# Cross-attention followed by a routed top-2 mixture-of-experts feed-forward layer

A Trainium2 kernel in raw Bass, and a series of changes to it. Each change is traced through the code, then its result is given.

The kernel runs an attention stage, routes each token to two of eight experts, and runs the expert layers over blocks of 128 gathered rows. SP streams the expert weights as 32 quarters of `QW` columns through the six slots of `stage` (quarters 6 to 11 have homes in `late`). ACT and Pool make the high parts `w_hi`, and the Vector engine and Pool subtract them into the low parts `w_lo`, counted by `lo_dve` and `lo_pool`, whose targets `low_done` computes. For most blocks Pool gathers token rows from `x_table`, PE transposes and multiplies, the Vector engine copies the result into `ysb`, and Pool scatters it to `y_table`. The first eight blocks are unrolled and the rest run in pairs; semaphore counts order every hand-over, and SP reads `y_table` back for the final sums.

## The inputs

The reference program's inputs, by name, type and shape:

~~~text
x: float32 [4, 256, 256]
ctx_1024: float32 [4, 256, 128]
g_xattn: float32 [1]
g_ffn: float32 [1]
L0_xattn_Wq: float32 [128, 128]
L0_xattn_bq: float32 [128]
L0_xattn_Wk: float32 [128, 128]
L0_xattn_bk: float32 [128]
L0_ffn_rw1: float32 [256, 128]
L0_ffn_rw2: float32 [128, 8]
L0_ffn_w1: float32 [8, 256, 1024]
L0_ffn_b1: float32 [8, 1024]
L0_ffn_w2: float32 [8, 1024, 256]
L0_ffn_b2: float32 [8, 256]
~~~

## The kernel

This version passes the check below. Parts that the changes do not touch are left out, as marked.

~~~python
import concourse.bass as bass
from concourse import mybir
from contextlib import ExitStack
P = 128
B, L, D = 4, 256, 256
C = 128
TOK = B * L
T = TOK // P
N_EXP, HID, TOPK = 8, 1024, 2
DC = D // P
HC = HID // P
RH = 128
EPS = 1e-5
BLOCKS = (TOPK * TOK + N_EXP + N_EXP * (P - 1)) // P
SLOTS = 1 << (BLOCKS * P - 1).bit_length()
ROWS_X = 1 + TOK + N_EXP
ZERO_TOKEN = 1 + TOK
SECOND = 2 * TOK
ROWS_Y = SECOND + TOK + 1
SKIP = 8 * TOK
QPE = 4
QUARTERS = QPE * N_EXP
QW = D * HID // P // 2
RING = 6
PIECE = 256
CAT = 2 * N_EXP + 1
PARTS_A, PARTS_B = (0, 0, 0, 1, 1, 2), (0, 1, 2, 0, 1, 0)
KCAT = len(PARTS_A) * CAT
BIG = 1e30
FIRST = 2 * C + 4
C_ID, C_UP, C_IOTA = 0, P, 2 * P
C_DESC = 3 * P
C_LT = C_DESC + N_EXP
C_THR = C_LT + N_EXP * (N_EXP + 1)
C_BLK = C_THR + N_EXP
C_TOK = C_BLK + BLOCKS
C_DUM = C_TOK + TOPK * T
C_END = C_DUM + N_EXP
C_TILE = C_END + N_EXP
C_PART = C_TILE + T
C_ALL = C_PART + 3
def flamingo_moe_kernel(nc, x, x_turned, ctx_turned, first, rw1, rw2, w1, b1_turned, w2, b2, consts, out):
    F32, F16, BF16, I32 = mybir.dt.float32, mybir.dt.float16, mybir.dt.bfloat16, mybir.dt.int32
    ALU = mybir.AluOpType
    ACT = mybir.ActivationFunctionType
    X = mybir.AxisListType.X
    ctx = ExitStack()
    with ctx:
        def sb(name, shape, dt):
            return ctx.enter_context(nc.sbuf_tensor(name, shape, dt))
        def sem(name):
            return ctx.enter_context(nc.semaphore(name))
        x_table = nc.dram_tensor("x_table", [ROWS_X, 2 * D], F16, kind="Internal").ap()
        y_table = nc.dram_tensor("y_table", [ROWS_Y, D], F32, kind="Internal").ap()
        w_table = nc.dram_tensor("w_table", [P * TOPK * T, 1], F32, kind="Internal").ap()
# ... lines 56 to 63 left out
        FIRST_LATE_HOME = 24
        def staged(q):
            return late[q - RING] if RING <= q < 2 * RING else stage[:, q % RING, :]
        w1_words = [w[:, :, :].bitcast(mybir.dt.int32).rearrange("p (e q) n -> p e (q n)", q=QPE) for w in (w_hi, w_lo)]
        FETCH_SLOT = QUARTERS % RING
# ... lines 69 to 121 left out
        TE = T * N_EXP
# ... lines 123 to 135 left out
        REST = BLOCKS - N_EXP
# ... lines 137 to 162 left out
        cb_split = cb_wide[:, 0:D]
        cat_split = lnx_flat[:, 4 * D:4 * D + T * KCAT // 2].bitcast(BF16).rearrange("p (t e) -> p t e", t=T)
        zeros = lnx_flat[:, 7 * D:8 * D]
        owner = prob[:, :, :, :].rearrange("p a b n -> p (a b n)").bitcast(F16).rearrange("p (u t n) -> p u t n", u=2, t=T)
        last_token = sb("last_token", [P, 2], F32)
        last_row = sb("last_row", [P, 2], I32)
        last_f = sb("last_f", [P, 2], F32)
        last_i = sb("last_i", [P, 4, 2], I32)
        w_slot = sb("w_slot", [P, 2], F32)
        xg = probT[:, :, :, :].rearrange("p a b n -> p (a b n)").bitcast(F16).rearrange(
            "p (u n) -> p u n", u=4)
        xT = cfT[:, 0:2 * D].bitcast(F16).rearrange("p (u n) -> p u n", u=2)
        h_hi = cf[:, :, :].rearrange("p t n -> p (t n)").bitcast(F16).rearrange(
            "p (u c n) -> p u c n", u=2, c=HC)
        h_lo = lnT[:, :, :, :].rearrange("p a b n -> p (a b n)").bitcast(BF16).rearrange(
            "p (u c n) -> p u c n", u=2, c=HC)
        ysb = lnx_flat[:, 0:4 * D].rearrange("p (u n) -> p u n", u=4)
        yw_hi = [ysb[:, 2 + u, 0:P].bitcast(F16) for u in range(2)]
        yw_lo = [ysb[:, 2 + u, P:D].bitcast(BF16) for u in range(2)]
        bank = [ctx.enter_context(nc.psum_tensor(f"bank{i}", [P, 512], F32)) for i in range(8)]
        tokens_p = bank[1][:, L:L + T]
        dlg = bank[3][:, 0:TE].rearrange("p (t e) -> p t e", t=T)
        scratch = bank[6]
        lg2, sc, dlg2 = [scratch[:, TE * n:TE * n + TE].rearrange("p (t e) -> p t e", t=T) for n in range(3)]
        at = 3 * TE
        pick = scratch[:, at:at + TOPK * T].rearrange("p (k t) -> p k t", k=TOPK)
        slot, r_i = [scratch[:, at + n * TOPK * T:at + (n + 1) * TOPK * T].bitcast(I32) for n in (1, 2)]
        r_f = scratch[:, at + 3 * TOPK * T:at + 4 * TOPK * T]
        second = scratch[:, 4 * TE:5 * TE].rearrange("p (t e) -> p t e", t=T)
        sprod = scratch[:, 6 * TE:8 * TE].rearrange("p (k t e) -> p k t e", k=TOPK, t=T)
        aside = [bank[2 + u][:, 2 * P:4 * P] for u in range(2)]
        tile_of = [aside[u][:, 0:T] for u in range(2)]
        ident = cst[:, C_ID:C_ID + P]
        desc = cst[:, C_DESC:C_DESC + N_EXP]
        lt = cst[:, C_LT:C_LT + N_EXP * (N_EXP + 1)].rearrange("p (a b) -> p a b", a=N_EXP)
# ... lines 198 to 210 left out
        in_late = [sem(f"in_late{r}") for r in range(RING)]
        hi_ready, lo_pool, lo_dve = sem("hi_ready"), sem("lo_pool"), sem("lo_dve")
        v_step = sem("v_step")
        small_ready, zero_ready, zero_sent = sem("small_ready"), sem("zero_ready"), sem("zero_sent")
        filler_ready = sem("filler_ready")
        var_ready, std_ready = sem("var_ready"), sem("std_ready")
        tg_ready = sem("tg_ready")
        q_done, k_done, q_ready, k_ready = sem("q_done"), sem("k_done"), sem("q_ready"), sem("k_ready")
        energy, max_ready, exp_ready, prob_ready = sem("energy"), sem("max_ready"), sem("exp_ready"), sem("prob_ready")
        tr_p, probT_ready = sem("tr_p"), sem("probT_ready")
        mixed, x2_ready, xn_ready = sem("mixed"), sem("x2_ready"), sem("xn_ready")
        tr_xn, xnT_ready, xnT_v, rh_done, rh_ready, logits = sem("tr_xn"), sem("xnT_ready"), sem("xnT_v"), sem("rh_done"), sem("rh_ready"), sem("logits")
        high_ready, split_ready = sem("high_ready"), sem("split_ready")
        table_sent = [sem("table_sent0"), sem("table_sent1")]
        choice_ready, counted, onehot_ready, rest_ready, codes_done, index_ready, eb_ready = [
            sem(n) for n in ("choice_ready", "counted", "onehot_ready", "rest_ready", "codes_done", "index_ready",
                             "eb_ready")]
        yidx_ready = sem("yidx_ready")
        elg_ready, hh_ready, hi_pool = sem("elg_ready"), sem("hh_ready"), sem("hi_pool")
        w1_fetched = [sem("w1_fetched0"), sem("w1_fetched1")]
        gcol_ready, ycol_ready = sem("gcol_ready"), sem("ycol_ready")
        gathered = [sem(f"gathered{s}") for s in range(4)]
        used_ready = sem("used_ready")
        scattered = [sem(f"scattered{s}") for s in range(4)]
        tr_x, xT_ready, h_done, gelu_done, h_ready, y_done, y_ready = [
            sem(n) for n in ("tr_x", "xT_ready", "h_done", "gelu_done", "h_ready", "y_done", "y_ready")]
        tr_cat, catT_ready, cat_ready, cat_split_ready, cb_ready, in_cb, out_ready, out_sent = [
            sem(n) for n in ("tr_cat", "catT_ready", "cat_ready", "cat_split_ready", "cb_ready", "in_cb", "out_ready",
                             "out_sent")]
        wk_ready, place_ready = sem("wk_ready"), sem("place_ready")
        weights_sent, row_ready, zeros_ready, zeros_sent, in_w_slot, owner_ready = [
            sem(n) for n in ("weights_sent", "row_ready", "zeros_ready", "zeros_sent", "in_w_slot", "owner_ready")]
        high_y, low_y = [[sem(f"{n}_y{u}") for u in range(2)] for n in ("high", "low")]
        first_scaled, first_added, both_added, all_added = [
            sem(n) for n in ("first_scaled", "first_added", "both_added", "all_added")]
        in_y = [[sem(f"in_y{k}_{q}") for q in range(T // 2)] for k in range(TOPK)]
        DVE_QUARTERS = (4, 5, 10, 11, 12, 13, 15, 17, 18, 19, 20, 22, 24, 25, 26, 28, 29, 30, 31)
        POOL_HIGHS = (0, 1, 2, 3, 7)
        def loaded_w(q):
            if RING <= q < 2 * RING:
                return in_late[q - RING], 16
            return in_w[q % RING], 16 * (q // RING + (q < RING))
        def homes_free(engine, q):
            if q >= FIRST_LATE_HOME:
                wait_weights(engine, 2 * RING - 1)
        def high_done(q):
            mine = [k for k in range(q + 1) if (k in POOL_HIGHS) == (q in POOL_HIGHS)]
            return (hi_pool if q in POOL_HIGHS else hi_ready), len(mine)
        def by_dve(q):
            return q in DVE_QUARTERS
        def low_done(q):
            mine = [k for k in range(max(q, 7) + 1 if q in (6, 7) else q + 1) if by_dve(k) == by_dve(q)]
            return (lo_dve if by_dve(q) else lo_pool), len(mine)
        def wait_weights(engine, q):
            for dve in (False, True):
                mine = [k for k in range(q + 1) if by_dve(k) == dve]
                if mine:
                    engine.wait_ge(*low_done(mine[-1]))
        FIRST_DEV, SECOND_DEV = (1, 3), (2, 4, 5, 6)
        JN = BLOCKS // 2
        LEAST = (TOPK * TOK + N_EXP + P - 1) // P
        LEAST_LAST, LEAST_ODD = (LEAST - 1) // 2, LEAST // 2
        def count(engine, col, least, most):
            return engine.value_load(used_i[0:1, col:col + 1], min_val=0, max_val=most - least) + least
        def last_pair(engine):
            return count(engine, 0, LEAST_LAST, JN - 1)
        def odd_blocks(engine):
            return count(engine, 1, LEAST_ODD, JN)
        def used_blocks(engine):
            return count(engine, 2, LEAST, BLOCKS)
        OUT_BANK = (2, 3, 6, 7)
        FOUR = 4
        NS = N_EXP
        JS = NS // 2
        def static(i):
            return isinstance(i, int) and i < NS
        def xg_slot(i, u):
            return i % 4 if static(i) else u
        Y_SLOT = (0, 1, 2, 3, 2, 3, 0, 1)
        def y_slot(i, u):
            return Y_SLOT[i] if static(i) else u
        def scattered_by(i, u):
            if static(i):
                return scattered[Y_SLOT[i]], 16 * (i // 4 + 1)
            return scattered[u], 8 * (i - u) - 16
        def slot_free(engine, i, u):
            if not static(i):
                engine.wait_ge(scattered[u], 8 * (i - u) - 32)
            elif i >= 4:
                engine.wait_ge(scattered[Y_SLOT[i]], 16)
        def tokens_in(i, u):
            if static(i):
                return gathered[i % 4], 16 * (i // 4 + 1)
            return gathered[u], 8 * (i - u) - 16
        block = ctx.enter_context(nc.Block())
        @block.sync
        def _(sp):
            def load_x(h):
                sp.dma_start(xs[:, 4 * h:4 * h + 4, :],
                             x[2 * h:2 * h + 2, :, :].rearrange("b (p j) n -> p b j n", p=P)).then_inc(in_x[h], 16)
            def load_xT(h):
                dst = lnT[:, :, :, :].rearrange("p a b n -> p (a b n)") if h == 0 else lnx_flat[:, 4 * D:8 * D]
                sp.dma_start(dst, x_turned[:, 4 * D * h:4 * D * h + 4 * D]).then_inc(in_xT[h], 16)
# ... lines 314 to 317 left out
            for q in range(QUARTERS):
                if q >= 2 * RING:
                    before = q - RING if q >= 3 * RING else q - 2 * RING
                    sp.wait_ge(*high_done(before))
                    sp.wait_ge(*low_done(before))
                if q == 18:
# ... lines 324 to 341 left out
            def fetch_w1(j, u):
# ... lines 343 to 345 left out
                for h in range(2):
                    sp.dma_start(w1f[:, u, h, :].bitcast(I32).unsqueeze(1),
                                 w1_words[h][:, bass.ds(e, 1), 0:QW]).then_inc(w1_fetched[u], 16)
            sp.wait_ge(eb_ready, 1)
            wait_weights(sp, QUARTERS - 3)
# ... lines 351 to 374 left out
            sp.wait_ge(zeros_sent, 32)
            sp.wait_ge(scattered[0], 16 * jl - 32)
            sp.wait_ge(scattered[1], 16 * odd - 48)
            for k, q in [(k, q) for k in range(TOPK) for q in range(T // 2)]:
                r0 = 1 + k * SECOND + 2 * q * P
                sp.dma_start((y_in, y_in2)[k][:, 2 * q:2 * q + 2, :],
                             y_table[r0:r0 + 2 * P, :].rearrange("(p t) n -> p t n", p=P)).then_inc(in_y[k][q], 16)
            for q in range(T // 2):
                sp.wait_ge(out_ready, q + 1)
                sp.dma_start(out.rearrange("b (p j) n -> p b j n", p=P)[:, q, :, :],
                             y_in[:, 2 * q:2 * q + 2, :]).then_inc(out_sent, 16)
            sp.wait_ge(out_sent, 16 * (T // 2))
        @block.gpsimd
        def _(pool):
            wait = pool.wait_ge
            def pieces(q, a, b):
                wait(*high_done(q))
                homes_free(pool, q)
                for n in range(a, b, PIECE):
                    last = nc.gpsimd.tensor_tensor(out=w_lo[:, q, n:n + PIECE], in0=staged(q)[:, n:n + PIECE],
                                                   in1=w_hi[:, q, n:n + PIECE], op=ALU.subtract)
                if b == QW:
                    last.then_inc(lo_pool, 1)
            def lows(a, b):
                for q in range(a, b):
                    if by_dve(q):
                        continue
                    pieces(q, 0, QW)
            def own(a, b):
                for q in range(a, b):
                    wait(*loaded_w(q))
                    nc.gpsimd.tensor_copy(w_hi[:, q, :], staged(q)).then_inc(hi_pool, 1)
                    lows(q, q + 1)
            def token_low(b):
                wait(high_ready, b + 1)
                hi_p, lo_p = split[b][:, :, 0:D], split[b][:, :, D:2 * D].bitcast(BF16)
                nc.gpsimd.tensor_tensor(out=lo_p, in0=lnx[:, 2 * b:2 * b + 2, :], in1=hi_p,
                                        op=ALU.subtract).then_inc(split_ready, 1)
            def hold(n):
                nc.gpsimd.tensor_tensor(out=held[:, n:n + 1], in0=cst[:, 0:1], in1=cst[:, 0:1], op=ALU.add)
            def gather(i, u):
                s = xg_slot(i, u)
                if static(i):
                    rows = gidx[:, i:i + 1]
                else:
                    nc.gpsimd.tensor_copy(gcol[:, s:s + 1], gidx[:, bass.ds(i, 1)]).then_inc(gcol_ready, 1)
                    wait(gcol_ready, i - NS + 1)
                    hold(NS + 2 + u)
                    rows = gcol[:, s:s + 1]
                nc.gpsimd.indirect_dma_start(
                    out=xg[:, s, :], out_offset=None, in_=x_table,
                    in_offset=bass.IndirectOffsetOnAxis(ap=rows, axis=0)).then_inc(gathered[s], 16)
            def refill(i, u, freed, landed):
                wait(tr_x, freed + 1)
                wait(gathered[xg_slot(i, u)], landed)
                gather(i, u)
            def put(i, u):
                slot_free(pool, i, u)
                if static(i):
                    rows = yidx[:, i:i + 1]
                else:
                    nc.gpsimd.tensor_copy(ycol[:, u:u + 1], yidx[:, bass.ds(i, 1)]).then_inc(ycol_ready, 1)
                    wait(ycol_ready, i - NS + 1)
                    rows = ycol[:, u:u + 1]
                wait(y_ready, i + 1)
                hold(i if static(i) else NS + u)
                nc.gpsimd.indirect_dma_start(
                    out=y_table, out_offset=bass.IndirectOffsetOnAxis(ap=rows, axis=0),
                    in_=ysb[:, y_slot(i, u), :], in_offset=None, bounds_check=ROWS_Y - 1,
                    oob_is_err=False).then_inc(scattered[y_slot(i, u)], 16)
            wait(in_cst, 16)
            nc.gpsimd.tensor_copy(ident16[:, :], ident)
            nc.gpsimd.tensor_copy(identb[:, :], ident)
            nc.gpsimd.tensor_copy(upper16[:, :], cst[:, C_UP:C_UP + P])
            nc.gpsimd.tensor_copy(iota16[:, :], cst[:, C_IOTA:C_IOTA + P])
            nc.gpsimd.tensor_copy(dumb[:, :], dcode).then_inc(small_ready, 1)
            own(0, 4)
            token_low(0)
            own(7, 8)
            token_low(1)
            pieces(6, 0, PIECE)
            token_low(2)
            token_low(3)
            pieces(6, PIECE, QW)
            lows(8, 10)
            wait(index_ready, 1)
            wait(zero_sent, 32)
            for u in range(2):
                wait(table_sent[u], 32)
            for i in range(3):
                gather(i, i % 2)
            lows(14, 15)
            gather(3, 1)
            refill(4, 0, 0, 16)
            refill(5, 1, 1, 16)
            refill(6, 0, 2, 16)
            lows(16, 17)
            wait(yidx_ready, 1)
            put(0, 0)
            refill(7, 1, 3, 16)
            lows(21, 22)
            put(1, 1)
            lows(23, 24)
            put(2, 0)
            put(3, 1)
            wait(index_ready, 2)
            refill(NS, 0, 4, 32)
            refill(NS + 1, 1, 5, 32)
            lows(27, 28)
            put(4, 0)
            put(5, 1)
            def pair(j):
                for u in range(2):
                    refill(2 * j + 2 + u, u, 2 * j + u, 16 * (j - 1))
                    put(2 * j - 2 + u, u)
            pool.wait_ge(used_ready, 1)
            jl, odd, used = last_pair(pool), odd_blocks(pool), used_blocks(pool)
            pair(JS)
            nc.gpsimd.memset(zeros, 0.0).then_inc(zeros_ready, 1)
            for u, b in ((0, 2 * jl), (1, 2 * odd - 1)):
                nc.gpsimd.tensor_copy(last_row[:, u:u + 1], yidx[:, bass.ds(b, 1)]).then_inc(row_ready, 1)
            pair(JS + 1)
            pair(JS + 2)
            wait(zeros_ready, 1)
            wait(row_ready, 2)
            for u in range(2):
                nc.gpsimd.indirect_dma_start(
                    out=y_table, out_offset=bass.IndirectOffsetOnAxis(ap=last_row[:, u:u + 1], axis=0),
                    in_=zeros, in_offset=None, bounds_check=ROWS_Y - 1, oob_is_err=False).then_inc(zeros_sent, 16)
            pair(JS + 3)
            wait(weights_sent, 16)
            wait(place_ready, 1)
            for u in range(2):
                nc.gpsimd.indirect_dma_start(
                    out=w_slot[:, u:u + 1], out_offset=None, in_=w_table,
                    in_offset=bass.IndirectOffsetOnAxis(ap=last_i[:, 0, u:u + 1], axis=0)).then_inc(in_w_slot, 16)
            with pool.Fori(JS + 4, JN - 1) as j:
                with pool.If(j < jl):
                    pair(j)
# ... lines 514 to 516 left out
            for q in range(T // 2):
                wait(first_scaled, q + 1)
                nc.gpsimd.tensor_tensor(out=y_in[:, 2 * q:2 * q + 2, :], in0=y_in[:, 2 * q:2 * q + 2, :],
                                        in1=xs[:, 2 * q:2 * q + 2, :], op=ALU.add).then_inc(first_added, 1)
        @block.scalar
        def _(act):
            for h in range(2):
                act.dma_start(cfT[:, 512 * h:512 * h + 512], ctx_turned[:, 512 * h:512 * h + 512]).then_inc(in_ctx[h], 16)
            def high(a, b):
                for q in range(a, b):
                    act.wait_ge(*loaded_w(q))
                    homes_free(act, q)
                    nc.scalar.activation(w_hi[:, q, :], staged(q), ACT.Copy).then_inc(hi_ready, 1)
            act.wait_ge(zero_ready, 1)
            act.dma_start(x_table[0:1, :], zrow[0:1, :]).then_inc(zero_sent, 16)
# ... lines 532 to 541 left out
            def exps(b):
                act.wait_ge(max_ready, b + 1)
                for j in range(2):
                    nc.scalar.activation(prob_of[b][:, j, :], bank[e_bank[b]][:, L * j:L * j + L], ACT.Exp, bias=nmax[:, 2 * b + j:2 * b + j + 1],
                                         accum_out=rsum[:, 2 * b + j:2 * b + j + 1]).then_inc(exp_ready, 1)
            def probT_copy(b):
                act.wait_ge(tr_p, b + 1)
                if b >= 2:
                    act.wait_ge(mixed, b - 1)
                nc.scalar.activation(probT[:, b % 2, :, :], bank[e_bank[b]][:, :].rearrange("p (c n) -> p c n", c=2),
                                     ACT.Copy).then_inc(probT_ready, 1)
            def xnT_copy(b):
                act.wait_ge(tr_xn, b + 1)
                if b >= 2:
                    act.wait_ge(rh_done, b - 1)
                nc.scalar.activation(xnT[:, b % 2, :, :], bank[e_bank[b]][:, :].rearrange("p (c n) -> p c n", c=2),
                                     ACT.Copy).then_inc(xnT_ready, 1)
            def router_gelu(b):
                act.wait_ge(rh_done, b + 1)
                if b == 3:
                    act.wait_ge(logits, 1)
                nc.scalar.activation(rh[:, b % 3, :], bank[3 + b][:, 0:L], ACT.Gelu).then_inc(rh_ready, 1)
            def token_high(b):
                act.wait_ge(xn_ready, 2 * b + 2)
                if b >= 2:
                    act.wait_ge(mixed, b + 1)
                nc.scalar.activation(split[b][:, :, 0:D], lnx[:, 2 * b:2 * b + 2, :], ACT.Copy).then_inc(high_ready, 1)
            def send(b):
                act.wait_ge(split_ready, b + 1)
                act.dma_start(x_table[1 + L * b:1 + L * b + L, :].rearrange("(p j) n -> p j n", p=P),
                              split[b][:, :, :]).then_inc(table_sent[b % 2], 16)
            def deviation(n, out, var):
                act.wait_ge(var_ready, max(n, 3) if n > 1 else 1)
                nc.scalar.activation(out, var, ACT.Sqrt, bias=eps[:, :]).then_inc(std_ready, 1)
            def second_deviation(b):
                deviation(SECOND_DEV[b], rstd2[:, 2 * b:2 * b + 2], mv2[:, 2 * b:2 * b + 2, 1])
# ... lines 578 to 645 left out
            def catT_copies():
                act.wait_ge(tr_cat, 1)
                for h in range(2):
                    nc.scalar.activation(catT[:, 4 * P * h:4 * P * (h + 1)], aside[h].bitcast(BF16)[0:KCAT, :],
                                         ACT.Copy).then_inc(catT_ready, 1)
# ... lines 651 to 662 left out
            def high_of_y(i, u):
                act.wait_ge(y_done, i + 1)
                act.wait_ge(in_w_slot, 32)
                act.wait_ge(scattered[2 + u], 32)
                nc.scalar.activation(yw_hi[u], bank[4 + u][:, 0:D], ACT.Copy, scale=w_slot[:, u:u + 1]).then_inc(high_y[u], 1)
            def scale_first(q):
                act.wait_ge(in_y[0][q], 16)
                for t in (2 * q, 2 * q + 1):
                    last = nc.scalar.activation(y_in[:, t, :], y_in[:, t, :], ACT.Copy, scale=wk[:, 0, t:t + 1])
                last.then_inc(first_scaled, 1)
# ... lines 673 to 685 left out
        def _(dve):
            steps = [0]
            def step(ins):
                steps[0] += 1
                ins.then_inc(v_step, 1)
                dve.wait_ge(v_step, steps[0])
            def low(q):
                dve.wait_ge(*high_done(q))
                homes_free(dve, q)
                nc.vector.tensor_tensor(out=w_lo[:, q, :], in0=staged(q), in1=w_hi[:, q, :],
                                        op=ALU.subtract).then_inc(lo_dve, 1)
            nc.vector.memset(filler, 1.0).then_inc(filler_ready, 1)
            nc.vector.memset(eps[:, :], EPS)
# ... lines 699 to 707 left out
            def maxima(b):
                dve.wait_ge(energy, b + 1)
                nc.vector.tensor_reduce(out=nmax[:, 2 * b:2 * b + 2],
                                        in_=bank[e_bank[b]][:, :].rearrange("p (j n) -> p j n", j=2),
                                        axis=X, op=ALU.max, negate=True).then_inc(max_ready, 1)
            def shares(b):
                dve.wait_ge(exp_ready, 2 * b + 2)
# ... lines 715 to 720 left out
            def stats(t0, t1):
                for t in range(t0, t1):
                    last = nc.vector.bn_stats(bns[:, t, :], xs[:, t, :])
                return last
            def means(t0, t1):
                for t in range(t0, t1):
                    last = nc.vector.bn_aggr(mv[:, t, :], bns[:, t, :])
                last.then_inc(var_ready, 1)
# ... lines 729 to 735 left out
            def residual(b):
                dve.wait_ge(mixed, b + 1)
                for t in (2 * b, 2 * b + 1):
                    nc.vector.scalar_tensor_tensor(out=xs[:, t, :], in0=bank[3 + b][:, L * (t % 2):L * (t % 2) + L],
                                                   scalar=pull[:, t:t + 1], in1=xs[:, t, :],
                                                   op0=ALU.mult, op1=ALU.add).then_inc(x2_ready, 1)
            def second_stats(b):
                for t in (2 * b, 2 * b + 1):
# ... lines 744 to 749 left out
            def second_norm(b):
# ... lines 751 to 755 left out
                for t in (2 * b, 2 * b + 1):
                    nc.vector.scalar_tensor_tensor(out=lnx[:, t, :], in0=xs[:, t, :], scalar=mv2[:, t, 0:1],
                                                   in1=inverse[:, t % 2:t % 2 + 1].broadcast_to([P, D]),
                                                   op0=ALU.subtract, op1=ALU.mult).then_inc(xn_ready, 1)
            dve.wait_ge(in_x[0], 16)
            step(stats(0, 4))
# ... lines 762 to 782 left out
            second_stats(2)
            second_norm(1)
            residual(3)
            second_stats(3)
            second_norm(2)
            second_norm(3)
            dve.wait_ge(tr_xn, 3)
            dve.wait_ge(rh_done, 1)
            nc.vector.tensor_copy(xnT[:, 0, :, :], bank[0][:, :].rearrange("p (c n) -> p c n", c=2)).then_inc(xnT_v, 1)
            dve.wait_ge(small_ready, 2)
            low(4)
            low(5)
            def e_bc(ap):
                return ap.unsqueeze(1).broadcast_to(te)
            def t_bc(ap):
                return ap.unsqueeze(2).broadcast_to(te)
            dve.wait_ge(logits, B)
            lg = bank[1][:, 0:T * N_EXP].rearrange("p (t e) -> p t e", t=T)
            for k in range(TOPK):
                src, below = (lg, dlg) if k == 0 else (lg2, dlg2)
                step(nc.vector.tensor_reduce(out=top[:, k, :], in_=src, axis=X, op=ALU.max))
                step(nc.vector.tensor_tensor(out=below, in0=src, in1=t_bc(top[:, k, :]), op=ALU.subtract))
                step(nc.vector.scalar_tensor_tensor(out=sc, in0=below, scalar=0.0, in1=e_bc(desc),
                                                    op0=ALU.is_equal, op1=ALU.mult))
                step(nc.vector.tensor_reduce(out=pick[:, k, :], in_=sc, axis=X, op=ALU.max))
                step(nc.vector.tensor_tensor(out=E16[:, 0, :, :] if k == 0 else second, in0=e_bc(desc),
                                             in1=t_bc(pick[:, k, :]), op=ALU.is_equal))
                if k == 0:
                    step(nc.vector.scalar_tensor_tensor(out=lg2, in0=E16[:, 0, :, :], scalar=-BIG,
                                                        in1=lg, op0=ALU.mult, op1=ALU.add))
            nc.vector.tensor_tensor(out=M16[:, T - 1:2 * T - 1, :], in0=E16[:, 0, :, :], in1=second,
                                    op=ALU.add).then_inc(choice_ready, 1)
            kte = [P, TOPK, T * N_EXP]
            e2 = E16[:, :, :, :].rearrange("p k t e -> p k (t e)")
# ... lines 817 to 840 left out
            nc.vector.scalar_tensor_tensor(out=gidx[:, 0:N_EXP], in0=code[:, 0:N_EXP], scalar=-1.0, in1=first,
                                           op0=ALU.mult, op1=ALU.max).then_inc(index_ready, 1)
            nc.vector.tensor_copy(rank_s[:, :], rank)
            step(nc.vector.tensor_reduce(out=nexp[:, :], in_=bank[4][:, P:P + T * N_EXP].rearrange(
# ... lines 845 to 848 left out
            def scatter_rows(a, b, c, spare):
                nc.vector.tensor_scalar(spare, c, 0.0, float(SKIP), ALU.is_equal, ALU.mult)
                step(nc.vector.tensor_scalar(yt2[:, a:b], c, 0.0, float(SECOND), ALU.is_lt, ALU.mult))
                step(nc.vector.tensor_tensor(out=spare, in0=spare, in1=yt2[:, a:b], op=ALU.add))
                step(nc.vector.tensor_tensor(out=yidx[:, a:b], in0=spare, in1=gidx[:, a:b], op=ALU.add))
            def counts_of_choices():
                nc.vector.tensor_reduce(out=tot[:, :, :],
                                        in_=bank[5][:, 0:P].rearrange("p (k t e) -> p k e t", k=TOPK, t=T),
                                        axis=X, op=ALU.add).then_inc(yidx_ready, 1)
            def rest_of_starts(spare):
                many = spare[:, 0:N_EXP]
# ... lines 860 to 919 left out
            def rest_of_indices(spare):
# ... lines 921 to 925 left out
                scatter_rows(N_EXP, BLOCKS, c, spare[:, 0:REST])
                nc.vector.tensor_copy(held_v[:, :], spare[:, 0:1]).then_inc(index_ready, 1)
            def xT_copy(i, u):
                dve.wait_ge(tr_x, i + 1)
                if not isinstance(i, int) or i > 1:
                    dve.wait_ge(h_done, 2 * i - 2)
                nc.vector.tensor_copy(xT[:, u, :].bitcast(I32),
                                      bank[2 + u][:, 0:D].bitcast(I32)).then_inc(xT_ready, 1)
            def hidden_of(u, half):
                return bank[(0 if u == 0 else 6) + half][:, :].rearrange("p (c n) -> p c n", n=P)
            def hidden_low(i, u, half):
                cs = slice(4 * half, 4 * half + 4)
                dve.wait_ge(hh_ready, 2 * i + half + 1)
                nc.vector.tensor_tensor(out=h_lo[:, u, cs, :], in0=hidden_of(u, half), in1=h_hi[:, u, cs, :],
                                        op=ALU.subtract).then_inc(h_ready, 1)
            def y_copy(i, u):
                dve.wait_ge(y_done, i + 1)
                slot_free(dve, i, u)
                nc.vector.tensor_copy(ysb[:, y_slot(i, u), :], bank[4 + u][:, 0:D]).then_inc(y_ready, 1)
            wp2 = wprod.rearrange("p k t e -> p k (t e)")
            def weights_of_choices():
# ... lines 947 to 967 left out
            def constant_sum():
                nc.vector.tensor_tensor(out=cat[:, :, 0:N_EXP], in0=dcat[:, 0, :, :], in1=dcat[:, 1, :, :], op=ALU.add)
                nc.vector.scalar_tensor_tensor(out=cat[:, :, 2 * N_EXP:CAT], in0=mv[:, :, 0:1], scalar=-1.0,
                                               in1=pull[:, :].unsqueeze(2), op0=ALU.mult, op1=ALU.mult)
                nc.vector.tensor_tensor(out=cat[:, :, N_EXP:2 * N_EXP], in0=wprod[:, 0, :, :], in1=wprod[:, 1, :, :],
                                        op=ALU.add).then_inc(cat_ready, 1)
            def cat_parts():
                dve.wait_ge(cat_ready, 1)
# ... lines 976 to 978 left out
                step(nc.vector.tensor_copy(part[3], cat_rest))
                nc.vector.tensor_tensor(out=part[5], in0=cat_rest, in1=part[3], op=ALU.subtract).then_inc(cat_split_ready, 1)
                nc.vector.tensor_copy(part[1], part[0]).then_inc(cat_split_ready, 1)
                nc.vector.tensor_copy(part[2], part[0]).then_inc(cat_split_ready, 1)
                nc.vector.tensor_copy(part[4], part[3]).then_inc(cat_split_ready, 1)
            def constant_parts():
                dve.wait_ge(in_cb, 16 * 2 * len(PARTS_B))
                step(nc.vector.tensor_copy(cb_parts[0], cb[:, :]))
                step(nc.vector.tensor_tensor(out=cb_rest, in0=cb[:, :], in1=cb_parts[0], op=ALU.subtract))
                step(nc.vector.tensor_copy(cb_parts[1], cb_rest))
                step(nc.vector.tensor_tensor(out=cb_parts[2], in0=cb_rest, in1=cb_parts[1], op=ALU.subtract))
            def constant_choice():
# ... lines 991 to 994 left out
                nc.vector.scalar_tensor_tensor(out=cb_split, in0=cb_parts[2], scalar=in_part[2], in1=cb_split,
                                               op0=ALU.mult, op1=ALU.add).then_inc(cb_ready, 1)
            def places_of_weights():
                for u, b in ((0, 2 * loaded["last_pair"]), (1, 2 * loaded["odd_blocks"] - 1)):
                    step(nc.vector.tensor_copy(last_f[:, u:u + 1], yidx[:, bass.ds(b, 1)]))
                row, part, batch, odd_token = [last_i[:, n, :] for n in range(4)]
                step(nc.vector.tensor_scalar(row, last_f[:, :], 1.0, None, ALU.subtract))
                nc.vector.tensor_scalar(part, row, L - 2, 3, ALU.bitwise_and, ALU.logical_shift_left)
                nc.vector.tensor_scalar(batch, row, 8, T + B - 1, ALU.logical_shift_right, ALU.bitwise_and)
# ... lines 1004 to 1006 left out
            def owners(u, b):
                step(nc.vector.tensor_copy(last_token[:, u:u + 1], gidx[:, bass.ds(b, 1)]))
                step(nc.vector.tensor_scalar(tile_of[u], tile_base, last_token[:, u:u + 1], 0.5, ALU.add, ALU.mult))
                for t in range(0, T, FOUR):
                    nc.vector.tensor_tensor(out=owner[:, u, t:t + FOUR, :], in0=iota16[:, :].unsqueeze(1).broadcast_to(kf),
                                            in1=tile_of[u][:, t:t + FOUR].unsqueeze(2).broadcast_to(kf),
                                            op=ALU.is_equal).then_inc(owner_ready, 1)
            scatter_rows(0, N_EXP, first, scratch[:, 0:N_EXP])
            counts_of_choices()
            low(10)
            low(11)
            xT_copy(0, 0)
            low(12)
            xT_copy(1, 1)
            low(13)
            hidden_low(0, 0, 0)
            ahead = {0: (15,), 1: (18,), 2: (20,), 3: (22,), 4: (25,), 5: (26,), 6: (30,)}
            behind = {0: (17,), 1: (19,), 3: (24,), 5: (28, 29), 6: (31,)}
            for i in range(NS - 1):
                u = i % 2
                for q in ahead[i]:
                    low(q)
                hidden_low(i, u, 1)
                xT_copy(i + 2, u)
                if i == 1:
                    rest_of_starts(aside[u])
                elif i == 2:
                    rest_of_blocks(aside[u])
                elif i == 3:
                    rest_of_indices(aside[u])
                elif i == 4:
                    experts_of_blocks(aside[u])
                    used_counts(aside[u])
                for q in behind.get(i, ()):
                    low(q)
                hidden_low(i + 1, 1 - u, 0)
                y_copy(i, u)
            def pair(j, between=(), behind=()):
                i = 2 * j
                hidden_low(i - 1, 1, 1)
                xT_copy(i + 1, 1)
                hidden_low(i, 0, 0)
                y_copy(i - 1, 1)
                for work in between:
                    work()
                hidden_low(i, 0, 1)
                xT_copy(i + 2, 0)
                hidden_low(i + 1, 1, 0)
                y_copy(i, 0)
                for work in behind:
                    work()
            loaded = {}
            def load_last_pair():
                dve.wait_ge(used_ready, 1)
                loaded["last_pair"] = last_pair(dve)
            def load_odd_blocks():
                loaded["odd_blocks"] = odd_blocks(dve)
            def load_used_blocks():
                loaded["used_blocks"] = used_blocks(dve)
# ... lines 1066 to 1074 left out
            def low_of_y(u):
                dve.wait_ge(high_y[u], 1)
                nc.vector.scalar_tensor_tensor(out=yw_lo[u], in0=bank[4 + u][:, 0:D], scalar=w_slot[:, u:u + 1], in1=yw_hi[u],
                                               op0=ALU.mult, op1=ALU.subtract).then_inc(low_y[u], 1)
            def add_second(q):
                dve.wait_ge(first_added, q + 1)
# ... lines 1081 to 1088 left out
            def add_last(q):
                dve.wait_ge(both_added, q + 1)
                dve.wait_ge(all_added, q + 1)
                nc.vector.tensor_tensor(out=y_in[:, 2 * q:2 * q + 2, :], in0=bank[OUT_BANK[q]][:, :].rearrange(
                    "p (t n) -> p t n", t=2), in1=y_in[:, 2 * q:2 * q + 2, :], op=ALU.add).then_inc(out_ready, 1)
            def add_rest():
                add_second(2)
                add_last(0)
                add_second(3)
                for q in range(1, T // 2):
                    add_last(q)
# ... lines 1100 to 1120 left out
            def keep_busy(n, b, data):
                for _ in range(n):
                    mm(bank[b][:, :], data[:, 0:P], data, start=True, stop=True)
            pe.wait_ge(filler_ready, 1)
            keep_busy(6, 0, filler)
            def project(h):
                if h == 0:
                    pe.wait_ge(in_first, 16)
                pe.wait_ge(in_ctx[h], 16)
                mm(bank[3 + h][:, :], wqkT[:, 0, :], cfT[:, 512 * h:512 * h + 512], start=True, stop=True).then_inc(q_done, 1)
                mm(bank[5 + h][:, :], wqkT[:, 1, :], cfT[:, 512 * h:512 * h + 512], start=True, stop=True).then_inc(k_done, 1)
# ... lines 1132 to 1248 left out
            def load_experts(j):
                pe.load(experts, eb[0:1, bass.ds(2 * j - 1, 2)])
# ... lines 1251 to 1277 left out
            def ups(i, u, e, half, x_count, h_count=None):
                for c in range(4 * half, 4 * half + 4):
                    if h_count is not None and c % 4 == 3:
                        pe.wait_ge(h_ready, h_count)
                    up(i, u, e, c, x_count)
            def downs(u, e, half, w1_next=None):
                for c in range(4 * half, 4 * half + 4):
                    down(u, e, c, w1_next if c == HC - 1 else None)
            def w1_count(j):
                return 32 * j - 32 * (JS - 1)
# ... lines 1288 to 1323 left out
            def pair(j):
                x_count, h_count, w1_next, ea, eb_ = counts_at(j)
                half_block(2 * j, 0, ea, 0, x_count[0], h_count[0], None)
                half_block(2 * j, 0, ea, 1, x_count[0], h_count[1], w1_next[0])
                load_experts(j + 1)
                half_block(2 * j + 1, 1, eb_, 0, x_count[1], h_count[2], None)
                half_block(2 * j + 1, 1, eb_, 1, x_count[1], h_count[3], w1_next[1])
# ... lines 1331 to 1344 left out
            def constants_of(q):
                t = 2 * q
                mm(bank[OUT_BANK[q]][:, :], catT[:, P * t:P * t + P], cb_wide, start=True, stop=False)
                mm(bank[OUT_BANK[q]][:, D:2 * D], catT[:, P * t + P:P * t + 2 * P], cb_split, start=False, stop=False)
# ... lines 1349 to 1357 left out
            def first_constants():
                pe.wait_ge(cb_ready, 2)
                pe.wait_ge(catT_ready, 2)
                constants_of(0)
                constants_of(1)
# ... lines 1363 to 1412 left out
def kernel(**inputs):
# ... lines 1414 to 1435 left out
    for name, a in laid_out.items():
        a = _np.ascontiguousarray(a)
        arrays[f"in_{name}"] = a
        args.append(nc.dram_tensor(f"in_{name}", a.shape, _mybir.dt.from_np(a.dtype), kind="ExternalInput").ap())
    a = shape_constants()
    arrays["in_consts"] = a
    args.append(nc.dram_tensor("in_consts", a.shape, _mybir.dt.from_np(a.dtype), kind="ExternalInput").ap())
    args.append(nc.dram_tensor("out_0", (B, L, D), _mybir.dt.float32, kind="ExternalOutput").ap())
# ... lines 1444 to 1447 left out
~~~

## The check

Each version is built for the chip and then run in the instruction-level simulator with its race detector on. The run must end, and the outputs must be finite and agree with the reference within bounds. A version can fail by a data race (a PSUM bank conflict among them), a semaphore race, a deadlock, NaN or inf, wrong values, a read of memory that it has not written, or a refusal by the build. The simulator fills memory that was never written with NaN and refuses most reads of bytes that still belong to an earlier tile.

## Change 1, to the kernel above

This one passes the check and is taken as given; some later changes start from it.

~~~diff
--- before.py
+++ after.py
@@ -399,7 +399,12 @@
                 for q in range(a, b):
                     if by_dve(q):
                         continue
-                    pieces(q, 0, QW)
+                    wait(*high_done(q))
+                    homes_free(pool, q)
+                    for n in range(0, QW, PIECE):
+                        last = nc.gpsimd.tensor_tensor(out=w_lo[:, q, n:n + PIECE], in0=staged(q)[:, n:n + PIECE],
+                                                       in1=w_hi[:, q, n:n + PIECE], op=ALU.subtract)
+                    last.then_inc(lo_pool, 1)
             def own(a, b):
                 for q in range(a, b):
                     wait(*loaded_w(q))
~~~

## Change 2, on top of change 1

~~~diff
--- before.py
+++ after.py
@@ -244,7 +244,7 @@
         first_scaled, first_added, both_added, all_added = [
             sem(n) for n in ("first_scaled", "first_added", "both_added", "all_added")]
         in_y = [[sem(f"in_y{k}_{q}") for q in range(T // 2)] for k in range(TOPK)]
-        DVE_QUARTERS = (4, 5, 10, 11, 12, 13, 15, 17, 18, 19, 20, 22, 24, 25, 26, 28, 29, 30, 31)
+        DVE_QUARTERS = (4, 5, 6, 10, 11, 12, 13, 15, 17, 18, 19, 21, 22, 24, 25, 26, 28, 29, 30, 31)
         POOL_HIGHS = (0, 1, 2, 3, 7)
         def loaded_w(q):
             if RING <= q < 2 * RING:
@@ -387,14 +387,6 @@
         @block.gpsimd
         def _(pool):
             wait = pool.wait_ge
-            def pieces(q, a, b):
-                wait(*high_done(q))
-                homes_free(pool, q)
-                for n in range(a, b, PIECE):
-                    last = nc.gpsimd.tensor_tensor(out=w_lo[:, q, n:n + PIECE], in0=staged(q)[:, n:n + PIECE],
-                                                   in1=w_hi[:, q, n:n + PIECE], op=ALU.subtract)
-                if b == QW:
-                    last.then_inc(lo_pool, 1)
             def lows(a, b):
                 for q in range(a, b):
                     if by_dve(q):
@@ -456,31 +448,27 @@
             own(0, 4)
             token_low(0)
             own(7, 8)
-            token_low(1)
-            pieces(6, 0, PIECE)
-            token_low(2)
-            token_low(3)
-            pieces(6, PIECE, QW)
+            for b in range(1, 4):
+                token_low(b)
             lows(8, 10)
             wait(index_ready, 1)
             wait(zero_sent, 32)
             for u in range(2):
                 wait(table_sent[u], 32)
-            for i in range(3):
+            for i in range(4):
                 gather(i, i % 2)
-            lows(14, 15)
-            gather(3, 1)
             refill(4, 0, 0, 16)
             refill(5, 1, 1, 16)
+            lows(14, 15)
             refill(6, 0, 2, 16)
             lows(16, 17)
             wait(yidx_ready, 1)
             put(0, 0)
             refill(7, 1, 3, 16)
-            lows(21, 22)
+            lows(20, 21)
             put(1, 1)
+            put(2, 0)
             lows(23, 24)
-            put(2, 0)
             put(3, 1)
             wait(index_ready, 2)
             refill(NS, 0, 4, 32)
@@ -797,6 +785,7 @@
             dve.wait_ge(small_ready, 2)
             low(4)
             low(5)
+            low(6)
             def e_bc(ap):
                 return ap.unsqueeze(1).broadcast_to(te)
             def t_bc(ap):
@@ -1025,8 +1014,8 @@
             xT_copy(1, 1)
             low(13)
             hidden_low(0, 0, 0)
-            ahead = {0: (15,), 1: (18,), 2: (20,), 3: (22,), 4: (25,), 5: (26,), 6: (30,)}
-            behind = {0: (17,), 1: (19,), 3: (24,), 5: (28, 29), 6: (31,)}
+            ahead = {0: (15,), 1: (18,), 2: (19,), 3: (22,), 4: (25,), 5: (26,), 6: (30,)}
+            behind = {0: (17,), 2: (21,), 3: (24,), 5: (28, 29), 6: (31,)}
             for i in range(NS - 1):
                 u = i % 2
                 for q in ahead[i]:
~~~

The low parts of quarters 6 and 21 move to the Vector engine and that of 20 to Pool, `pieces` is removed, and Pool's gathers, refills, lows and puts are reordered. Two things are to be checked: whether each engine computes its quarters in the order `low_done` counts them, and whether no Pool wait on `tr_x` or `y_ready` depends on a `w_lo` quarter queued behind it.

Pool's quarters are now 0, 1, 2, 3, 7, 8, 9, 14, 16, 20, 23, 27. Its calls `own(0, 4)`, `own(7, 8)` and the `lows` for 8 to 9, 14, 16, 20, 23 and 27 take them in that ascending order. The Vector engine runs 4, 5, 6, 10 to 13, then from `ahead` and `behind` 15, 17, 18, 19, 21, 22, 24, 25, 26, 28 to 31, also ascending. `low_done` returns a quarter's rank in its list; for 6 and 7, with the range reaching 7, it gives 3 and 5, again the ranks.

Block i below 8 uses quarters 4i to 4i+3. `xT_copy(k, ...)` waits on `tr_x`, so block k's transposes precede its matmuls and need only quarters below 4k. `y_copy(i, u)` follows `hidden_low(i + 1, 1 - u, 0)`, and the matmuls behind both use none above 4i+7. By their matmuls, the refills of 4 and 5 need quarters below 4, with 14 behind; refill 6 below 8, with 16 behind; `put(0, 0)` and refill 7 below 12, with 20 behind; `put(1, 1)` and `put(2, 0)` up to 15, with 23 behind; `put(3, 1)` and the refills of 8 and 9 up to 19, with 27 behind. `low(21)` needs load 21, which SP issues behind load 20, released by Pool's 14, and `low(22)` needs load 22, released by Pool's 16; Pool issues both earlier.

Verdict: it passes the check.

Result: the version passed the check.

## Change 3, on top of change 2

~~~diff
--- before.py
+++ after.py
@@ -259,7 +259,7 @@
         def by_dve(q):
             return q in DVE_QUARTERS
         def low_done(q):
-            mine = [k for k in range(max(q, 7) + 1 if q in (6, 7) else q + 1) if by_dve(k) == by_dve(q)]
+            mine = [k for k in range(q + 1) if by_dve(k) == by_dve(q)]
             return (lo_dve if by_dve(q) else lo_pool), len(mine)
         def wait_weights(engine, q):
             for dve in (False, True):
@@ -438,7 +438,7 @@
                 nc.gpsimd.indirect_dma_start(
                     out=y_table, out_offset=bass.IndirectOffsetOnAxis(ap=rows, axis=0),
                     in_=ysb[:, y_slot(i, u), :], in_offset=None, bounds_check=ROWS_Y - 1,
-                    oob_is_err=False).then_inc(scattered[y_slot(i, u)], 16)
+                    oob_is_err=False, compute_op=ALU.add).then_inc(scattered[y_slot(i, u)], 16)
             wait(in_cst, 16)
             nc.gpsimd.tensor_copy(ident16[:, :], ident)
             nc.gpsimd.tensor_copy(identb[:, :], ident)
~~~

`low_done` counts quarters up to `q` without the special case for 6 and 7, and the scatter in `put` adds into `y_table` instead of overwriting it. Two things are to be checked: whether the counts for quarters 6 and 7 match the order in which `lo_dve` and `lo_pool` are raised, and whether every `y_table` row that `put` addresses holds defined, correct data before the add.

`DVE_QUARTERS` holds 4, 5 and 6, so for quarter 6 `range(7)` gives three entries, and `low(4)`, `low(5)`, `low(6)` raise `lo_dve` in that order. For quarter 7 Pool's list is 0, 1, 2, 3, 7, which is 5; `own(0, 4)` raises four and `own(7, 8)` the fifth. Both counts match their programs.

`y_table` is declared with `kind="Internal"`, and the scatter in `put` gives a row its data. As a plain copy it asked nothing of the row. With `compute_op=ALU.add` the DMA reads its destination and writes the sum back (the Trainium skill, "DMA: Bandwidth & Descriptors"). `put(0, 0)` is the first scatter on Pool's queue. The scatter of `zeros` stands after `pair(JS + 2)` and covers only the rows in `last_row`, so it prepares nothing for block 0.

The rows named by `yidx[:, 0:1]` thus hold never-written memory, which the simulator fills with NaN, and NaN plus `ysb` is NaN. SP reads these rows back for the final sums. On a chip the add would take in leftover HBM bytes, so the values could be wrong there too.

Verdict: it produces NaN or inf.

Result: the version produced NaN or inf.

~~~text
NonfiniteError: y_table has 2048 nan elements, 100%
~~~

## Change 4, on top of change 1

~~~diff
--- before.py
+++ after.py
@@ -244,7 +244,7 @@
         first_scaled, first_added, both_added, all_added = [
             sem(n) for n in ("first_scaled", "first_added", "both_added", "all_added")]
         in_y = [[sem(f"in_y{k}_{q}") for q in range(T // 2)] for k in range(TOPK)]
-        DVE_QUARTERS = (4, 5, 10, 11, 12, 13, 15, 17, 18, 19, 20, 22, 24, 25, 26, 28, 29, 30, 31)
+        DVE_QUARTERS = (4, 5, 6, 10, 11, 12, 13, 15, 17, 18, 19, 21, 22, 24, 25, 26, 28, 29, 30, 31)
         POOL_HIGHS = (0, 1, 2, 3, 7)
         def loaded_w(q):
             if RING <= q < 2 * RING:
@@ -1025,8 +1025,8 @@
             xT_copy(1, 1)
             low(13)
             hidden_low(0, 0, 0)
-            ahead = {0: (15,), 1: (18,), 2: (20,), 3: (22,), 4: (25,), 5: (26,), 6: (30,)}
-            behind = {0: (17,), 1: (19,), 3: (24,), 5: (28, 29), 6: (31,)}
+            ahead = {0: (15,), 1: (18,), 2: (19,), 3: (22,), 4: (25,), 5: (26,), 6: (30,)}
+            behind = {0: (17,), 2: (21,), 3: (24,), 5: (28, 29), 6: (31,)}
             for i in range(NS - 1):
                 u = i % 2
                 for q in ahead[i]:
~~~

`DVE_QUARTERS` gains 6 and 21 and loses 20, and the `ahead` and `behind` tables swap quarter 20 for 21 and move 19; the Pool program stays. Two things are to be checked: whether `w_lo` for quarters 6, 20 and 21 is computed by the engine that `by_dve` names, and whether `lo_dve` and `lo_pool` reach each count `low_done` returns only once the named quarters are finished.

`by_dve(6)` is now true, yet Pool still runs `pieces(6, 0, PIECE)` and `pieces(6, PIECE, QW)`, and the second raises `lo_pool`. Quarter 21 agrees: `lows(21, 22)` skips it and `behind[2]` names it. For 20, `ahead[2]` now names 19, and Pool's ranges stay (8, 10), (14, 15), (16, 17), (21, 22), (23, 24) and (27, 28), so `w_lo` for 20 stays unwritten.

Pool raises `lo_pool` in the order 0, 1, 2, 3, 7, 6, 8, 9, 14, so quarter 9 makes 8 and quarter 14 makes 9. `low_done(14)` counts 0, 1, 2, 3, 7, 8, 9, 14, which is 8. Before loading quarter 20 SP waits on `high_done(14)` and `low_done(14)`. Once the high part of 14 exists, the finished quarter 9 lets the load through. `20 % RING` and `14 % RING` are both 2, so the load can overwrite `stage[:, 2, :]` while `lows(14, 15)` still reads it.

This comes before the missing quarter 20 matters. Load 20 follows load 19, released when `low(15)` brings `lo_dve` to 7 during block 0; quarter 20 belongs to block 5.

Verdict: it fails with a data race.

Result: the version failed with a data race.

~~~text
RaceCondition: Single-core race (core 0)
WRITE(stage) without proper synchronization with prior op READ(stage) which is Pool instruction #55, but this WRITE is only synchronized with Pool instructions through #51. The current op is SDMA packets on HWDGE queue of SP (qSPDynamicHW) engines 0,1,2,3,4,5,6,7,8,9,10,11,12,13,14,15 (#29 on engine 0).
Prior Instruction I-537 :  PL TensorTensor wait:S[hi_ready]>=10 out=[dt.bfloat16@w_lo_set+14336:[[32768, 128], [1, 256]]] in=[dt.float32@stage_set+2048:[[6144, 128], [1, 256]], dt.float16@w_hi_set+14336:[[32768, 128], [1, 256]]] op=AluOpType.subtract 
[cut]
~~~

## Change 5, on top of change 2

~~~diff
--- before.py
+++ after.py
@@ -259,7 +259,7 @@
         def by_dve(q):
             return q in DVE_QUARTERS
         def low_done(q):
-            mine = [k for k in range(max(q, 7) + 1 if q in (6, 7) else q + 1) if by_dve(k) == by_dve(q)]
+            mine = [k for k in range(q + 1) if by_dve(k) == by_dve(q)]
             return (lo_dve if by_dve(q) else lo_pool), len(mine)
         def wait_weights(engine, q):
             for dve in (False, True):
@@ -785,7 +785,6 @@
             dve.wait_ge(small_ready, 2)
             low(4)
             low(5)
-            low(6)
             def e_bc(ap):
                 return ap.unsqueeze(1).broadcast_to(te)
             def t_bc(ap):
~~~

`low_done` loses its special case for quarters 6 and 7, and the call `low(6)` is removed from the Vector program. Two things are to be checked: whether the counts `low_done` gives for `lo_dve` agree with the sequence of `low` calls that raise it, and whether `w_lo[:, 6, :]` is written by some engine before the matmuls read it.

For quarter 6 `low_done` counts 4, 5, 6 and returns `lo_dve` 3. The Vector program runs `low(4)`, `low(5)` and then, after the routing work, `low(10)`. Each raises `lo_dve` by 1, so 3 is reached by `low(10)`. Every later count up to that of quarter 30 is reached one call late: `low_done(12)` is 6, which `low(13)` makes. That delays the reuse of `stage` and the readers of those quarters, but for quarter 6 the count announces work that was not done.

`low(6)` wrote `w_lo[:, 6, :]` in the version it starts from. `by_dve(6)` is true, and Pool's calls go from `own(0, 4)` to `own(7, 8)` to `lows(8, 10)`, passing 6 by. `QPE` is 4 and `fetch_w1` takes `0:QW` of the 32-bit `w1_words`, each expert's first two quarters, as w1, so quarter 6 holds down weights of expert 1, used by block 1. `low(10)` stands before `xT_copy(0, 0)`, so the count is there in time, and the down matmuls read bytes never written.

A second fault waits behind it: 19 `low` calls against `low_done(31)` = 20. Quarter 31 belongs to expert 7, so block 1 meets its fault first. A chip would multiply leftover SBUF bytes.

Verdict: it reads memory that it has not written, or goes out of bounds.

Result: the version read memory that it had not written, or went out of bounds.

~~~text
RuntimeError: Attempt to read data for sbuf tensor w_lo (id: 7) accessed memory that's uninitialized
~~~

## Change 6, on top of change 2

~~~diff
--- before.py
+++ after.py
@@ -259,7 +259,7 @@
         def by_dve(q):
             return q in DVE_QUARTERS
         def low_done(q):
-            mine = [k for k in range(max(q, 7) + 1 if q in (6, 7) else q + 1) if by_dve(k) == by_dve(q)]
+            mine = [k for k in range(q + 1) if by_dve(k) == by_dve(q)]
             return (lo_dve if by_dve(q) else lo_pool), len(mine)
         def wait_weights(engine, q):
             for dve in (False, True):
~~~

`low_done` now lists the same engine's quarters up to `q` for every `q`, without extending the range to 7 for quarters 6 and 7. Two things are to be checked: whether the `lo_dve` count returned for quarter 6 is reached only after `low(6)` has finished, and whether the `lo_pool` count returned for quarter 7 matches the place of quarter 7 in Pool's order.

For quarter 6 the old range was `max(6, 7) + 1` = 8 and the new one is 7. Among 0 to 7, `DVE_QUARTERS` holds 4, 5 and 6; among 0 to 6 it holds the same three, so the count is 3 both times. The Vector program issues `low(4)`, `low(5)`, `low(6)` one after another, each with `.then_inc(lo_dve, 1)` on its subtraction. The queue is strict FIFO and an increment attached to an engine instruction fires on its completion (the Trainium skill, "PSUM — Partial Sum Buffer"). The third increment is the end of `low(6)`.

For quarter 7 the old range and the new one are both 8. Pool's quarters in it are 0, 1, 2, 3 and 7, so the count is 5. `own(0, 4)` passes each of four quarters through `lows(q, q + 1)`, which makes 4, and `own(7, 8)` does the same for 7 and makes 5. `lows(8, 10)` follows with 6 and 7, the ranks that `low_done(8)` and `low_done(9)` return. For other quarters the expression was already `q + 1`, so all waits keep their numbers.

Verdict: it passes the check.

Result: the version passed the check.

## Change 7, on top of change 2

~~~diff
--- before.py
+++ after.py
@@ -244,7 +244,7 @@
         first_scaled, first_added, both_added, all_added = [
             sem(n) for n in ("first_scaled", "first_added", "both_added", "all_added")]
         in_y = [[sem(f"in_y{k}_{q}") for q in range(T // 2)] for k in range(TOPK)]
-        DVE_QUARTERS = (4, 5, 6, 10, 11, 12, 13, 15, 17, 18, 19, 21, 22, 24, 25, 26, 28, 29, 30, 31)
+        DVE_QUARTERS = (4, 5, 10, 11, 12, 13, 15, 17, 18, 19, 20, 22, 24, 25, 26, 28, 29, 30, 31)
         POOL_HIGHS = (0, 1, 2, 3, 7)
         def loaded_w(q):
             if RING <= q < 2 * RING:
@@ -259,7 +259,7 @@
         def by_dve(q):
             return q in DVE_QUARTERS
         def low_done(q):
-            mine = [k for k in range(max(q, 7) + 1 if q in (6, 7) else q + 1) if by_dve(k) == by_dve(q)]
+            mine = [k for k in range(q + 1) if by_dve(k) == by_dve(q)]
             return (lo_dve if by_dve(q) else lo_pool), len(mine)
         def wait_weights(engine, q):
             for dve in (False, True):
~~~

`DVE_QUARTERS` again names 20 and omits 6 and 21, and `low_done` loses its special case for quarters 6 and 7; the engine programs stay. Two things are to be checked: whether the counts of `low_done` match the order in which `lo_dve` and `lo_pool` are raised, and whether `w_lo` for quarters 6, 20 and 21 is each written by the engine that `by_dve` names.

`low` does not ask `by_dve`, so the Vector engine still runs 4, 5, 6, 10, 11, 12 in that order, and `low(12)` brings `lo_dve` to 6. `low_done(12)` now lists 4, 5, 10, 11, 12 and returns 5, which `low(11)` already reaches. Before loading quarter 18 SP sets `before` to 12 and waits on `high_done(12)`, `hi_ready` 8, and on `lo_dve` 5.

`18 % RING` and `12 % RING` are both 0, so load 18 writes `stage[:, 0, :]`, the slot that `low(12)` reads through `staged(12)`. Between `low(11)` and `low(12)` stands `xT_copy(0, 0)`, which waits on `tr_x`. With `lo_dve` at 5 and the high part of 12 made, neither wait orders the DMA write after the subtraction: a race on `stage`.

As to owners, 6 and 21 are written by the Vector engine though `by_dve` says Pool. Quarter 20 is `by_dve`, so `lows(20, 21)` skips it, while `ahead[2]` and `behind[2]` name 19 and 21; it stays unwritten. Quarter 20 serves block 5, and load 18 already falls around block 0, so the race is met first.

Verdict: it fails with a data race.

Result: the version failed with a data race.

~~~text
RaceCondition: Single-core race (core 0)
WRITE(stage) without proper synchronization with prior op READ(stage) which is DVE instruction #117, but this WRITE is only synchronized with DVE instructions through #115. The current op is SDMA packets on HWDGE queue of SP (qSPDynamicHW) engines 0,1,2,3,4,5,6,7,8,9,10,11,12,13,14,15 (#27 on engine 0).
Prior Instruction I-1861 : DVE TensorTensor wait:S[hi_ready]>=8 out=[dt.bfloat16@w_lo_set+12288:[[32768, 128], [1, 1024]]] in=[dt.float32@stage_set:[[6144, 128], [1, 1024]], dt.float16@w_hi_set+12288:[[32768, 128], [1, 1024]]] op=AluOpType.subtract  update:S[lo_dve]++1
[cut]
~~~
